# A change to a kernel

A Trainium2 kernel in raw Bass. Each change is traced through the code before it is run; then its result is given, and at the end why.

## The inputs

From the reference program:

~~~python
kernel_name = 'mk_seq_preln_d1_jaxref_r8_77fbf1'
_drawn_inputs = setup_inputs
def setup_inputs(seed: int=0):
    np.random.seed(seed)
    _w = jnp.asarray
    def _L0_attn_setup():
        import jax, jax.numpy as jnp
        import numpy as np
        N_HEADS = 16
        key = jax.random.key(seed)
        ks = jax.random.split(key, 9)
        B, S, D = (2, 256, 256)
        s = 0.02
        return {'X': jax.random.normal(ks[0], (B, S, D), jnp.float32), 'Wq': jax.random.normal(ks[1], (D, D), jnp.float32) * s, 'bq': jax.random.normal(ks[2], (D,), jnp.float32) * s, 'Wk': jax.random.normal(ks[3], (D, D), jnp.float32) * s, 'bk': jax.random.normal(ks[4], (D,), jnp.float32) * s, 'Wv': jax.random.normal(ks[5], (D, D), jnp.float32) * s, 'bv': jax.random.normal(ks[6], (D,), jnp.float32) * s, 'Wo': jax.random.normal(ks[7], (D, D), jnp.float32) * s, 'bo': jax.random.normal(ks[8], (D,), jnp.float32) * s}
    _L0_attn_in = _L0_attn_setup()
    def _L0_ffn_setup():
        import jax, jax.numpy as jnp
        import numpy as np
        K_TOP = 2
        key = jax.random.key(seed)
        k0, k1, k2 = jax.random.split(key, 3)
        B, S, D, E, F = (4, 256, 256, 8, 256)
        x = jax.random.normal(k0, (B, S, D), dtype=jnp.float32)
        Wr = jax.random.normal(k1, (D, E), dtype=jnp.float32) * 0.02
        We = jax.random.normal(k2, (E, D, F), dtype=jnp.float32) * 0.02
        be = jnp.zeros((E, F), dtype=jnp.float32)
        return {'x': x, 'Wr': Wr, 'We': We, 'be': be}
    _L0_ffn_in = _L0_ffn_setup()
    _d = {'L0_attn_X': _L0_attn_in['X'], 'L0_attn_Wq': _L0_attn_in['Wq'], 'L0_attn_bq': _L0_attn_in['bq'], 'L0_attn_Wk': _L0_attn_in['Wk'], 'L0_attn_bk': _L0_attn_in['bk'], 'L0_attn_Wv': _L0_attn_in['Wv'], 'L0_attn_bv': _L0_attn_in['bv'], 'L0_attn_Wo': _L0_attn_in['Wo'], 'L0_attn_bo': _L0_attn_in['bo'], 'L0_ffn_Wr': _L0_ffn_in['Wr'], 'L0_ffn_We': _L0_ffn_in['We'], 'L0_ffn_be': _L0_ffn_in['be']}
    _x0 = _d['L0_attn_X']
    _d['L0_attn_X'] = jax.random.normal(jax.random.fold_in(jax.random.key(seed), 1), (1, 2048, 256), dtype=_x0.dtype)
    del _x0
    return _d
def setup_inputs(seed=0):
    import zlib
    import numpy as np
    out = dict(_drawn_inputs(seed))
    spreads = {'L0_ffn_be': (0.0, 0.1)}
    factors = {'L0_attn_Wq': 8.0,
     'L0_attn_bq': 8.0,
     'L0_attn_Wk': 8.0,
     'L0_attn_bk': 8.0,
     'L0_attn_Wv': 4.347,
     'L0_attn_bv': 2.722}
    for name, (base, spread) in spreads.items():
        noise = np.random.default_rng([zlib.crc32(name.encode()), seed]).standard_normal(out[name].shape)
        drawn = base * np.exp(spread * noise) if base else spread * noise
        out[name] = jnp.asarray(drawn.astype(out[name].dtype))
    for name, factor in factors.items():
        out[name] = (out[name] * factor).astype(out[name].dtype)
    return out
~~~

## The kernel

This version passes the check below. Parts that the changes do not touch are left out, as marked.

~~~python
from contextlib import ExitStack
import concourse.bass as bass
from concourse import mybir
from concourse.alu_op_type import AluOpType as ALU
F32 = mybir.dt.float32
BF16 = mybir.dt.bfloat16
U32 = mybir.dt.uint32
ACT = mybir.ActivationFunctionType
AX = mybir.AxisListType
P = 128
S = 2048
D = 256
H = 16
DH = D // H
E = 8
F = 256
EPS = 1e-5
NEG = -1e30
FC = D // P
NT = S // P
CW = 512
NC = S // CW
TC = CW // P
HG = 4
NG = H // HG
Q_PARTS = (0, 0, 0, 1, 1, 2)
K_PARTS = (0, 1, 2, 0, 1, 0)
TERMS = len(Q_PARTS)
SR = TERMS * DH
SX = SR + 3
VW = 32
M_RING = 3
M_LAG = 12
# ... lines 34 to 39 left out
STREAM = max_stream()
SN = len(STREAM)
M_END = [max(i for i, m in enumerate(STREAM) if m[0] == "max" and m[1] == c) for c in range(NC)]
LEAD = 92
def m_free(i):
    return M_RING if i >= SN % M_RING else SN % M_RING
def m_width(m):
    if m[0] == "turn":
        return P
    _, c, t, _, kc = m
    return CW if kc < c else (t + 1) * P
STEPS = [(c, kt) for c in range(NC) for kt in range(TC * (c + 1))]
SS = len(STEPS)
C_END = [max(s for s, (c, _) in enumerate(STEPS) if c == cc) for cc in range(NC)]
PV_LAG = 2
P_SLOTS = 4
DIAGS = NC * TC
def diag(s):
    c, kt = STEPS[s]
    return kt - TC * c if kt >= TC * c else None
def step_off(s):
    return P * (diag(s) or 0)
# ... lines 62 to 65 left out
    out, at, m_cols, s_cols = [], 0, 0, 0
# ... lines 67 to 75 left out
BODY = body_stream()
def stream_place(i, following):
    return SN - LEAD + i if following else i - LEAD
TURNS_BEFORE = sum(m[0] == "turn" for m in STREAM[1 + M_LAG:LEAD])
def turn_number(place):
    return 1 + TURNS_BEFORE + sum(m[0] == "turn" for m in (STREAM[LEAD:] + STREAM[:LEAD])[:place])
def build_program(nc, X, WqT, WkT, WvT, WoT, bq, bk, bv, bo, Wr, We, be, ident, trimask, out):
    ctx = ExitStack()
    with ctx:
        def sb(name, shape, dt=F32):
            return ctx.enter_context(nc.sbuf_tensor(name, shape, dt))
        def sem(name):
            return ctx.enter_context(nc.semaphore(name))
        qk_d = nc.dram_tensor("qk_parts", [2, 3, D, S], BF16, kind="Internal").ap()
        num_d = nc.dram_tensor("attn_num", [D, S], F32, kind="Internal").ap()
        den_d = nc.dram_tensor("attn_den", [H, S], F32, kind="Internal").ap()
        rden_d = nc.dram_tensor("attn_rden", [H, S], F32, kind="Internal").ap()
        x_sb = sb("x_sb", [P, NT, D])
        wq, wk, wv, wo = (sb(n, [P, FC, D]) for n in ("wq", "wk", "wv", "wo"))
# ... lines 95 to 97 left out
        bv_sb = sb("bv_sb", [P, D])
        bo_sb = sb("bo_sb", [P, D])
        bqk = sb("bqk", [P, 2, FC])
        bqk_half = sb("bqk_half", [P, 2, FC])
        id_f = sb("id_f", [P, P])
        id_b = sb("id_b", [P, P], BF16)
        tri = sb("tri", [P, CW])
        iota = sb("iota", [P, E])
        parts = sb("parts", [P, 2, 3, CW], BF16)
        V = sb("V", [P, NT, D])
        Vg = [sb(f"Vg{b}", [P, NT, HG, VW]) for b in range(2)]
        Qo = [sb(f"Qo{b}", [P, NC, HG, CW], BF16) for b in range(2)]
        Ko = [sb(f"Ko{b}", [P, HG, S], BF16) for b in range(2)]
# ... lines 111 to 116 left out
        mparts = sb("mparts", [P, 2, 5, HG * TC], BF16)
        mT = sb("mT", [3 * HG * TC, 2, P], BF16)
        st6 = sb("st6", [P, TC, 6])
        mv = sb("mv", [P, TC, 2])
        ve = sb("ve", [P, TC])
        rs = sb("rs", [P, TC])
        ta = sb("ta", [P, TC])
        neg_half = sb("neg_half", [P, TC])
        tb = sb("tb", [P, TC])
# ... lines 126 to 141 left out
        xh = q1f[:, 0:2 * TC * D].rearrange("p (b t d) -> p b t d", b=2, t=TC)
# ... lines 143 to 147 left out
        at = pr[:, 4096:5120].rearrange("p (f w) -> p f w", f=FC)
        xh2 = pr[:, 5120:6144].rearrange("p (t d) -> p t d", t=TC)
        xT2 = pr[:, 6144:8192].rearrange("p (b f w) -> p b f w", b=2, f=FC)
        yb = V[:, 0:2 * TC, :].rearrange("p (b t) d -> p b t d", b=2)
        ST = [ctx.enter_context(nc.psum_tensor(f"ST{i}", [P, 2, CW], F32)) for i in range(2)]
        MB = [ctx.enter_context(nc.psum_tensor(f"MB{i}", [P, CW], F32)) for i in range(M_RING)]
        OB = ctx.enter_context(nc.psum_tensor("OB", [P, CW], F32))
        PB = [OB, MB[2]]
        ring4 = [ST[0][:, 0, :], ST[0][:, 1, :], ST[1][:, 0, :], ST[1][:, 1, :]]
        x_loaded = [sem(f"x_loaded{c}") for c in range(NC)]
        w_loaded, v_loaded, e_loaded = sem("w_loaded"), sem("v_loaded"), sem("e_loaded")
        consts_ready = sem("consts_ready")
        var_ready, rsqrt_ready = sem("var_ready"), sem("rsqrt_ready")
        ln_step = sem("ln_step")
        xh_ready = sem("xh_ready")
        pro_ready, pro_done = sem("pro_ready"), sem("pro_done")
        bias_ready = sem("bias_ready")
        qf_ready, high_ready, rest_ready, mid_ready, low_ready = (
            sem(n) for n in ("qf_ready", "high_ready", "rest_ready", "mid_ready", "low_ready"))
        parts_stored = [sem(f"parts_stored{i}") for i in range(2)]
        v_biased = sem("v_biased")
        vg_set, vg_ready = sem("vg_set"), sem("vg_ready")
        ones_ready, ones_copied = sem("ones_ready"), sem("ones_copied")
        xb_ready = sem("xb_ready")
        first_ops = [sem(f"first_ops{c}") for c in range(NC)]
        ops_loaded = [sem(f"ops_loaded{b}") for b in range(2)]
        m_ready, m_done = sem("m_ready"), sem("m_done")
# ... lines 175 to 185 left out
        xh2_ready, xt2_psum, xt2_ready = sem("xh2_ready"), sem("xt2_psum"), sem("xt2_ready")
# ... lines 187 to 189 left out
        gt_psum, gt_ready, gb_ready, yb_ready = sem("gt_psum"), sem("gt_ready"), sem("gb_ready"), sem("yb_ready")
        y_stored = [sem(f"y_stored{i}") for i in range(2)]
        dve_passed, pool_passed, sp_passed = sem("dve_passed"), sem("pool_passed"), sem("sp_passed")
        PRO_F1 = 4 * NC
        TURN0 = SN - LEAD
        def phase1_order():
            out = [("T", 0, 0), ("T", 0, 1)]
            for c in range(NC):
                if c + 1 < NC:
                    out += [("T", c + 1, 0), ("T", c + 1, 1)]
                out += [("QK", c, 0, 0), ("QK", c, 0, 1)]
            return out
        PHASE2 = [("V", i) for i in range(NT // 2)] + [("QK", c, 1, s) for c in range(NC) for s in range(2)]
        PRO = phase1_order() + PHASE2
        M_CHUNK_START = [0] + [e + 1 for e in M_END[:-1]]
        block = ctx.enter_context(nc.Block())
        @block.sync
        def _(sp):
            xv = X.rearrange("(c t p) d -> c p t d", t=TC, p=P)
            def load_x(c):
                sp.dma_start(x_sb[:, TC * c:TC * (c + 1), :], xv[c]).then_inc(x_loaded[c], 16)
            for i in range(2):
                sp.sem_inc(o_stored[i], 16)
            load_x(0)
            sp.dma_start(id_f[:, :], ident).then_inc(w_loaded, 16)
            sp.dma_start(wq[:, :, :], WqT.rearrange("(a p) n -> p a n", p=P)).then_inc(w_loaded, 16)
            sp.dma_start(wk[:, :, :], WkT.rearrange("(a p) n -> p a n", p=P)).then_inc(w_loaded, 16)
            for side, b in enumerate((bq, bk)):
                sp.dma_start(bqk[:, side, :], b.rearrange("(a p) -> p a", p=P),
                             allow_slow_non_contiguous=True).then_inc(w_loaded, 16)
            for c in range(1, NC):
                load_x(c)
            sp.dma_start(tri[:, :], trimask).then_inc(v_loaded, 16)
            sp.dma_start(wv[:, :, :], WvT.rearrange("(a p) n -> p a n", p=P)).then_inc(v_loaded, 16)
            sp.dma_start(bv_sb[:, :], bv.partition_broadcast(P)).then_inc(v_loaded, 16)
            sp.dma_start(bo_sb[:, :], bo.partition_broadcast(P)).then_inc(v_loaded, 16)
            def store_parts(v, c, f, side):
                sp.wait_ge(low_ready, v + 1)
                dst = qk_d[side, :, P * f:P * (f + 1), CW * c:CW * (c + 1)].rearrange("a f q -> f a q")
                sp.dma_start(dst, parts[:, v % 2, :, :]).then_inc(parts_stored[v % 2], 16)
            for c in range(NC):
                for side in range(2):
                    store_parts(2 * c + side, c, 0, side)
                sp.wait_ge(parts_stored[0], 16 * (c + 1))
                sp.wait_ge(parts_stored[1], 16 * (c + 1))
                for n in range(TERMS):
                    rows = slice(DH * n, DH * (n + 1))
                    cols = slice(CW * c, CW * (c + 1))
                    sp.dma_start(Qo[0][rows, c, :, :], qk_d[0, Q_PARTS[n], 0:HG * DH, cols]
                                 .rearrange("(j d) q -> d j q", d=DH)).then_inc(first_ops[c], 16)
                    sp.dma_start(Ko[0][rows, :, cols], qk_d[1, K_PARTS[n], 0:HG * DH, cols]
                                 .rearrange("(j d) q -> d j q", d=DH)).then_inc(first_ops[c], 16)
            def load_group(b, row):
                for n in range(TERMS):
# ... lines 244 to 249 left out
                    sp.dma_start(Ko[b][rows, :, :], src.rearrange("(j d) q -> d j q", d=DH))\
                      .then_inc(ops_loaded[b], 16)
            def place_row(b, c, slot, m_seen):
                sp.wait_ge(m_done, m_seen)
                for n in range(3):
                    sp.dma_start(Qo[b][SR + n:SR + n + 1, c, :, :], mT[HG * TC * n:HG * TC * (n + 1), slot, :])\
                      .then_inc(mrow[slot], 16)
            turn_at = {i: m[1] for i, m in enumerate(STREAM[:LEAD]) if m[0] == "turn" and i > M_LAG}
            turns = sorted(turn_at.items())
            v = 2 * NC
            for c in range(NC):
                for side in range(2):
                    store_parts(v, c, 1, side)
                    v += 1
                if c < len(turns):
                    i, ch = turns[c]
                    place_row(0, ch, (ch + 1) % 2, i + 1)
            sp.dma_start(wo[:, :, :], WoT.rearrange("(a p) n -> p a n", p=P)).then_inc(e_loaded, 16)
            sp.dma_start(wr_sb[:, :, :], Wr.rearrange("(a p) e -> p a e", p=P)).then_inc(e_loaded, 16)
            for e in range(E):
                sp.dma_start(we_sb[:, :, F * e:F * (e + 1)], We[e].rearrange("(a p) f -> p a f", p=P))\
                  .then_inc(e_loaded, 16)
            sp.dma_start(be_sb[:, :], be).then_inc(e_loaded, 16)
            sp.wait_ge(parts_stored[0], 16 * 2 * NC)
            sp.wait_ge(parts_stored[1], 16 * 2 * NC)
            sp.wait_ge(st_ready, 1)
            sp.wait_ge(ones_ready, 1)
            sp.dma_start(Ko[1][SR:SX, :, :], Ko[0][SR:SX, :, :]).then_inc(ones_copied, 16)
            with sp.Fori(0, NG // 2) as it:
                for u in range(2):
                    m_base = LEAD + SN * (2 * it + u)
                    sp.wait_ge(st_ready, (2 * it + u) * (2 * SS) + 1)
                    sp.sem_inc(sp_passed, 1)
                    load_group(1 - u, (2 * it + 1) * (HG * DH) if u == 0 else (1 - it) * (2 * HG * DH))
# ... lines 284 to 334 left out
        def _(pe):
            def stream_entry(i, b, n, turn):
                m = STREAM[i]
                if not (isinstance(n, int) and n < M_RING):
                    pe.wait_ge(m_done, n + 1 - m_free(i))
                bank = MB[i % M_RING]
                if m[0] == "turn":
                    if not (isinstance(turn, int) and turn == 0):
                        pe.wait_ge(mparts_ready, turn)
                    slot = (m[1] + 1) % 2
                    nc.tensor.transpose(bank[0:5 * HG * TC, 0:P // 2].bitcast(BF16),
                                        mparts[:, slot, :, :].rearrange("p a m -> p (a m)"), id_b[:, :])\
                      .then_inc(m_ready, 1)
                    return
                _, c, t, j, kc = m
                w = m_width(m)
                nc.tensor.matmul(bank[:, 0:w], Qo[b][0:SR, c, j, P * t:P * (t + 1)],
                                 Ko[b][0:SR, j, CW * kc:CW * kc + w], start=True, stop=True).then_inc(m_ready, 1)
            def pro_bank(n, item):
                if n >= 4:
                    pe.wait_ge(pro_done, n - 3)
                bank = ring4[n % 4]
                if item[0] == "T":
                    _, c, f = item
                    if f == 0:
                        pe.wait_ge(xh_ready, c + 1)
                    for t in range(TC):
                        last = nc.tensor.transpose(bank[:, P * t:P * (t + 1)], xh[:, c % 2, t, P * f:P * (f + 1)],
                                                   id_f[:, :])
                elif item[0] == "QK":
                    _, c, f, side = item
                    pe.wait_ge(pro_done, 1 + PRO.index(("T", c, 1)))
                    for a in range(FC):
                        last = nc.tensor.matmul(bank, (wq, wk)[side][:, a, P * f:P * (f + 1)],
                                                xT[:, a, CW * c:CW * (c + 1)], start=(a == 0), stop=(a == FC - 1))
                else:
                    if item[1] == 0:
                        pe.wait_ge(v_loaded, 64)
                    for t in range(2):
                        kt = 2 * item[1] + t
                        for a in range(FC):
                            last = nc.tensor.matmul(bank[:, D * t:D * (t + 1)], xT[:, a, P * kt:P * (kt + 1)],
                                                    wv[:, a, :], start=(a == 0), stop=(a == FC - 1))
                last.then_inc(pro_ready, 1)
            pe.sem_inc(pv_done, P_SLOTS)
            pe.wait_ge(w_loaded, 80)
            for n in range(PRO_F1):
                pro_bank(n, PRO[n])
            pe.wait_ge(consts_ready, 2)
            n = PRO_F1
            turns = 0
            for i in range(LEAD):
                for c in range(NC):
                    if i == M_CHUNK_START[c]:
                        pe.wait_ge(first_ops[c], 16 * 2 * TERMS)
                stream_entry(i, 0, i, turns)
                turns += STREAM[i][0] == "turn"
                while n < len(PRO) and (n - PRO_F1) * LEAD < (i + 1) * len(PHASE2):
                    pro_bank(n, PRO[n])
                    n += 1
            pe.wait_ge(pro_done, len(PRO))
            with pe.Fori(0, NG // 2) as it:
                for u in range(2):
                    g = 2 * it + u
                    m_base = LEAD + SN * g
                    def scores(s, j, u=u, g=g, it=it):
                        c, kt = STEPS[s]
                        w = CW - step_off(s)
# ... lines 403 to 412 left out
                    def values(s, u=u, g=g, it=it):
# ... lines 414 to 421 left out
                        for j in range(HG):
                            last = nc.tensor.matmul(
                                OB[32 * j:32 * j + VW, CW - w:CW], Vg[u][:, kt, j, :],
                                probs[:, s % P_SLOTS, j, 0:w], start=(kt == 0), stop=(kt == TC * (c + 1) - 1),
                                tile_position=(0, 32 * j))
                        last.then_inc(pv_done, 1)
                    pe.wait_ge(vg_ready, g + 1)
                    pe.wait_ge((ones_ready, ones_copied)[u], (1, 16)[u])
                    for s in range(SS):
                        between = [[] for _ in range(HG + 1)]
                        for k, entry in enumerate(BODY[s]):
# ... lines 433 to 522 left out
        def _(act):
            act.sem_inc(exp_done, 2)
            act.sem_inc(o_out, 1)
            act.wait_ge(bias_ready, 1)
            v = 0
            pending = None
            def middle(v):
                act.wait_ge(rest_ready, v + 1)
                nc.scalar.activation(parts[:, v % 2, 1, :], r1[:, v % 2, :], ACT.Copy).then_inc(mid_ready, 1)
            for n, item in enumerate(PRO):
                act.wait_ge(pro_ready, n + 1)
                bank = ring4[n % 4]
                if item[0] == "T":
# ... lines 536 to 586 left out
        def _(dve):
            steps = [0]
            def link(ins):
                steps[0] += 1
                ins.then_inc(ln_step, 1)
                dve.wait_ge(ln_step, steps[0])
            norms = [0]
            def normalise(tile, put, done):
                for t in range(TC):
                    last = nc.vector.bn_stats(st6[:, t, :], tile(t))
                    if t < TC - 1:
                        steps[0] += 1
                        last.then_inc(ln_step, 1)
                link(last)
                for t in range(TC):
                    last = nc.vector.bn_aggr(mv[:, t, :], st6[:, t, :])
                    if t < TC - 1:
                        steps[0] += 1
                        last.then_inc(ln_step, 1)
                link(last)
                nc.vector.tensor_scalar(ve[:, :], mv[:, :, 1], EPS, None, ALU.add).then_inc(var_ready, 1)
                norms[0] += 1
                dve.wait_ge(rsqrt_ready, norms[0])
                link(nc.vector.scalar_tensor_tensor(ta[:, :], rs[:, :], -0.5, rs[:, :], ALU.mult, ALU.mult))
                link(nc.vector.tensor_tensor(tb[:, :], ta[:, :], ve[:, :], ALU.mult))
                link(nc.vector.scalar_tensor_tensor(ta[:, :], tb[:, :], 1.5, rs[:, :], ALU.add, ALU.mult))
                for t in range(TC):
                    last = nc.vector.tensor_scalar(put(t), tile(t), mv[:, t, 0:1], ta[:, t:t + 1],
                                                   ALU.subtract, ALU.mult)
                    if t < TC - 1:
                        steps[0] += 1
                        last.then_inc(ln_step, 1)
                last.then_inc(done, 1)
            def stream_entry(i, n, mrow_seen):
                m = STREAM[i]
                bank = MB[i % M_RING]
                dve.wait_ge(m_ready, n + 1)
                if m[0] == "turn":
                    slot = (m[1] + 1) % 2
                    if mrow_seen is not None:
                        dve.wait_ge(mrow[slot], mrow_seen)
                    nc.vector.tensor_copy(mT[:, slot, :], bank[0:3 * HG * TC, 0:P // 2].bitcast(BF16))\
                      .then_inc(m_done, 1)
                    return
                _, c, t, j, kc = m
                w = m_width(m)
                if kc < c:
                    nc.vector.tensor_reduce(pm[:, c, TC * j + t, kc:kc + 1], bank[:, 0:w], AX.X, ALU.max)\
                      .then_inc(m_done, 1)
                else:
                    if not (isinstance(n, int) and n < M_RING):
                        dve.wait_ge(m_done, n + 1 - m_free(i))
                    dve.sem_inc(dve_passed, 1)
                    nc.vector.tensor_tensor_reduce(
                        out=junk[:, i % M_RING, 0:w], in0=bank[:, 0:w], in1=tri[:, CW - w:CW], scale=1.0, scalar=NEG,
                        op0=ALU.add, op1=ALU.max, accum_out=pm[:, c, TC * j + t, kc:kc + 1]).then_inc(m_done, 1)
            def fold(c, n):
                dve.wait_ge(m_done, n + 1)
                nc.vector.tensor_reduce(mr[:, :], pm[:, c, :, :], AX.X, ALU.max, negate=True).then_inc(folded, 1)
            dve.wait_ge(w_loaded, 80)
            nc.vector.tensor_copy(id_b[:, :], id_f[:, :]).then_inc(consts_ready, 1)
            nc.vector.tensor_scalar(bqk_half[:, :, :], bqk[:, :, :], 0.5, None, ALU.mult).then_inc(bias_ready, 1)
            nc.vector.memset(mparts[:, :, :, :], 0.0).then_inc(consts_ready, 1)
            link(nc.vector.memset(pm[:, :, :, :], NEG))
            for c in range(NC):
                dve.wait_ge(x_loaded[c], 16)
                if c >= 2:
                    dve.wait_ge(pro_ready, 1 + PRO.index(("T", c - 2, 1)))
                normalise(lambda t: x_sb[:, TC * c + t, :], lambda t: xh[:, c % 2, t, :], xh_ready)
            dve.wait_ge(v_loaded, 64)
            for i in range(LEAD):
                stream_entry(i, i, None)
                if i in M_END:
# ... lines 660 to 682 left out
            def residual(c):
                for h in range(2):
                    dve.wait_ge(wo_ready, 2 * c + h + 1)
                    rows = x_sb[:, TC * c + 2 * h:TC * c + 2 * h + 2, :].rearrange("p t d -> p (t d)")
                    nc.vector.tensor_tensor(rows, PB[h][:, :], rows, ALU.add).then_inc(x1_ready, 1)
                dve.wait_ge(x1_ready, 2 * (c + 1))
                if c >= 1:
                    dve.wait_ge(xt2_psum, 2 * c)
                normalise(lambda t: x_sb[:, TC * c + t, :], lambda t: xh2[:, t, :], xh2_ready)
            def route(c):
                dve.wait_ge(lg_ready, c + 1)
                nc.vector.tensor_copy(lg[:, :, :], MB[0][:, 0:TC * E].rearrange("p (t e) -> p t e", e=E))\
                  .then_inc(lg_read, 1)
                dve.wait_ge(lg_read, c + 1)
                for t in range(TC):
                    link(nc.vector.max(top[:, t, :], lg[:, t, :]))
                for t in range(TC):
                    link(nc.vector.max_index(idx[:, t, :], top[:, t, :], lg[:, t, :]))
                nc.vector.tensor_tensor(gd[:, :], top[:, :, 1], top[:, :, 0], ALU.subtract).then_inc(gd_ready, 1)
                link(nc.vector.tensor_copy(idf[:, :, :], idx[:, :, 0:2]))
                dve.wait_ge(ge_ready, c + 1)
                link(nc.vector.tensor_scalar(gs[:, :], ge[:, :], 1.0, None, ALU.add))
                link(nc.vector.reciprocal(gw[:, :, 0], gs[:, :]))
                link(nc.vector.tensor_tensor(gw[:, :, 1], gw[:, :, 0], ge[:, :], ALU.mult))
                for t in range(TC):
                    for n, dst in ((0, g1), (1, g2)):
                        steps[0] += 1
                        nc.vector.tensor_scalar(dst[:, t, :], iota[:, :], idf[:, t, n:n + 1], gw[:, t, n:n + 1],
                                                ALU.is_equal, ALU.mult).then_inc(ln_step, 1)
                dve.wait_ge(ln_step, steps[0])
                nc.vector.tensor_tensor(gates[:, c % 2, :, :], g1[:, :, :], g2[:, :, :], ALU.add)\
                  .then_inc(gates_ready, 1)
                dve.wait_ge(gates_ready, c + 1)
# ... lines 716 to 726 left out
            def combine(c, t):
                y = yb[:, c % 2, t, :]
                for e2 in range(E // 2):
                    n = (TC * c + t) * (E // 2) + e2
                    dve.wait_ge(ex_ready, n + 1)
                    for h in range(2):
# ... lines 733 to 738 left out
                        else:
                            ins.then_inc(ex_done, 1)
                            dve.wait_ge(ex_done, n + 1)
            attn(0)
            dve.wait_ge(xb_ready, NC)
            residual(0)
            route(0)
            for c in range(NC):
                more = c + 1 < NC
# ... lines 748 to 759 left out
        def _(pool):
            steps = [0]
            def link(ins):
                steps[0] += 1
                ins.then_inc(vg_set, 1)
                pool.wait_ge(vg_set, steps[0])
            def split_maxima(c, number):
                split = mparts[:, (c + 1) % 2, :, :]
                pool.wait_ge(folded, number)
                pool.sem_inc(pool_passed, 1)
                def step(k, ins):
                    ins.then_inc(mpost_step, 1)
                    pool.wait_ge(mpost_step, (number - 1) * 3 + k)
                    pool.sem_inc(pool_passed, 1)
                step(1, nc.gpsimd.tensor_copy(split[:, 0, :], mr[:, :]))
                step(2, nc.gpsimd.tensor_tensor(mx[:, :], mr[:, :], split[:, 0, :], ALU.subtract))
                step(3, nc.gpsimd.tensor_copy(split[:, 1, :], mx[:, :]))
                nc.gpsimd.tensor_tensor(split[:, 2, :], mx[:, :], split[:, 1, :], ALU.subtract)\
                    .then_inc(mparts_ready, 1)
            def split_pair(v):
                for k in (v, v + 1):
                    pool.wait_ge(high_ready, k + 1)
                    nc.gpsimd.tensor_tensor(r1[:, k % 2, :], qf[:, k % 2, :], parts[:, k % 2, 0, :], ALU.subtract)\
                        .then_inc(rest_ready, 1)
                for k in (v, v + 1):
                    pool.wait_ge(mid_ready, k + 1)
                    nc.gpsimd.tensor_tensor(parts[:, k % 2, 2, :], r1[:, k % 2, :], parts[:, k % 2, 1, :],
                                            ALU.subtract).then_inc(low_ready, 1)
            def bias_values(k):
                pool.wait_ge(pro_done, PRO_F1 + 2 * (k + 1))
                rows = V[:, TC * k:TC * (k + 1), :]
                nc.gpsimd.tensor_tensor(rows, rows, bv_sb[:, :].unsqueeze(1).broadcast_to([P, TC, D]), ALU.add)\
                    .then_inc(v_biased, 1)
            def copy_values(b, col):
                src = V[:, :, bass.ds(col, HG * DH)].rearrange("p k (j d) -> p k j d", d=DH)
                pool.sem_inc(pool_passed, 1)
                nc.gpsimd.tensor_copy(Vg[b][:, :, :, 0:DH], src).then_inc(vg_ready, 1)
            nc.gpsimd.memset(Ko[0][SR:SX, :, :], 1.0).then_inc(ones_ready, 1)
            pool.wait_ge(ones_ready, 1)
            for e in range(E):
                steps[0] += 1
                nc.gpsimd.memset(iota[:, e:e + 1], float(e)).then_inc(vg_set, 1)
            for b in range(2):
                link(nc.gpsimd.memset(Vg[b][:, :, :, DH:VW], 0.0))
                link(nc.gpsimd.memset(Vg[b][:, :, :, DH:DH + 1], 1.0))
            link(nc.gpsimd.memset(neg_half[:, :], -0.5))
            norms = [0]
            def rsqrt():
                norms[0] += 1
                pool.wait_ge(var_ready, norms[0])
                nc.gpsimd.tensor_tensor(rs[:, :], ve[:, :], neg_half[:, :], ALU.pow).then_inc(rsqrt_ready, 1)
            rsqrt()
            rsqrt()
            for c in range(NC):
                split_pair(2 * c)
                if c + 2 < NC:
                    rsqrt()
            pool.wait_ge(v_loaded, 64)
            bias_values(0)
            bias_values(1)
            split_maxima(0, 1)
            bias_values(2)
            bias_values(3)
            pool.wait_ge(v_biased, NC)
            copy_values(0, 0)
            split_pair(2 * NC)
            split_maxima(1, 2)
            for c in range(1, NC):
                split_pair(2 * NC + 2 * c)
            for c in range(NC):
                rows = x_sb[:, TC * c:TC * (c + 1), :]
                pool.wait_ge(xh_ready, c + 1)
                nc.gpsimd.tensor_tensor(rows, rows, bo_sb[:, :].unsqueeze(1).broadcast_to([P, TC, D]), ALU.add)\
                    .then_inc(xb_ready, 1)
            with pool.Fori(0, NG // 2) as it:
                for u in range(2):
                    g = 2 * it + u
                    m_base = LEAD + SN * g
                    pool.wait_ge(pv_done, P_SLOTS + SS * g)
                    pool.sem_inc(pool_passed, 1)
                    copy_values(1 - u, (2 * it + 1) * (HG * DH) if u == 0 else (1 - it) * (2 * HG * DH))
                    for s in range(SS):
                        c, _ = STEPS[s]
                        if diag(s) is not None:
                            pool.wait_ge(exp_done, g * (2 * SS) + (2 * s + 4))
                            pool.sem_inc(pool_passed, 1)
                            block_ = probs[:, s % P_SLOTS, :, 0:P]
# ... lines 847 to 850 left out
                            if i in M_END:
                                place = stream_place(i, following)
                                split_maxima(M_END.index(i), NC * g + turn_number(place))
            for c in range(NC):
                rsqrt()
def kernel(L0_attn_X, L0_attn_Wq, L0_attn_bq, L0_attn_Wk, L0_attn_bk, L0_attn_Wv, L0_attn_bv, L0_attn_Wo, L0_attn_bo,
           L0_ffn_Wr, L0_ffn_We, L0_ffn_be):
    import numpy as np
    import concourse.bacc as bacc
    from concourse.bass_utils import run_bass_kernel_spmd
    def lay(a):
        return np.ascontiguousarray(a)
# ... lines 863 to 873 left out
    for name, a in arrays.items():
        feed["in_" + name] = a
        args[name] = nc.dram_tensor("in_" + name, a.shape, mybir.dt.from_np(a.dtype), kind="ExternalInput").ap()
    shape, dtype = (S, D), np.dtype("float32")
    out = nc.dram_tensor("out_y", shape, mybir.dt.from_np(dtype), kind="ExternalOutput").ap()
# ... lines 879 to 882 left out
~~~

## The check

Each version is built for the chip and then run in the instruction-level simulator with its race detector on. The run must end, and the outputs must be finite and agree with the reference within bounds. A version can fail by a data race, a semaphore race, a deadlock, NaN or inf, wrong values, a read of memory that it has not written, or a refusal by the build. The simulator fills memory that was never written with NaN and refuses most reads of bytes that still belong to an earlier tile.

## Change 1, to the kernel above

~~~diff
--- before.py
+++ after.py
@@ -103,6 +103,7 @@
         id_b = sb("id_b", [P, P], BF16)
         tri = sb("tri", [P, CW])
         iota = sb("iota", [P, E])
+        ones = sb("ones", [3, CW], BF16)
         parts = sb("parts", [P, 2, 3, CW], BF16)
         V = sb("V", [P, NT, D])
         Vg = [sb(f"Vg{b}", [P, NT, HG, VW]) for b in range(2)]
@@ -117,9 +118,9 @@
         mparts = sb("mparts", [P, 2, 5, HG * TC], BF16)
         mT = sb("mT", [3 * HG * TC, 2, P], BF16)
         st6 = sb("st6", [P, TC, 6])
-        mv = sb("mv", [P, TC, 2])
-        ve = sb("ve", [P, TC])
-        rs = sb("rs", [P, TC])
+        mv = sb("mv", [P, 2, TC, 2])
+        ve = sb("ve", [P, 2, TC])
+        rs = sb("rs", [P, 2, TC])
         ta = sb("ta", [P, TC])
         neg_half = sb("neg_half", [P, TC])
         tb = sb("tb", [P, TC])
@@ -155,7 +156,8 @@
         PB = [OB, MB[2]]
         ring4 = [ST[0][:, 0, :], ST[0][:, 1, :], ST[1][:, 0, :], ST[1][:, 1, :]]
         x_loaded = [sem(f"x_loaded{c}") for c in range(NC)]
-        w_loaded, v_loaded, e_loaded = sem("w_loaded"), sem("v_loaded"), sem("e_loaded")
+        id_loaded, w_loaded, v_loaded, e_loaded = sem("id_loaded"), sem("w_loaded"), sem("v_loaded"), sem("e_loaded")
+        tri_loaded, biases_loaded = sem("tri_loaded"), sem("biases_loaded")
         consts_ready = sem("consts_ready")
         var_ready, rsqrt_ready = sem("var_ready"), sem("rsqrt_ready")
         ln_step = sem("ln_step")
@@ -165,10 +167,9 @@
         qf_ready, high_ready, rest_ready, mid_ready, low_ready = (
             sem(n) for n in ("qf_ready", "high_ready", "rest_ready", "mid_ready", "low_ready"))
         parts_stored = [sem(f"parts_stored{i}") for i in range(2)]
-        v_biased = sem("v_biased")
         vg_set, vg_ready = sem("vg_set"), sem("vg_ready")
-        ones_ready, ones_copied = sem("ones_ready"), sem("ones_copied")
-        xb_ready = sem("xb_ready")
+        ones_ready, ones_placed = sem("ones_ready"), [sem(f"ones_placed{b}") for b in range(2)]
+        xb_ready, iota_ready = sem("xb_ready"), sem("iota_ready")
         first_ops = [sem(f"first_ops{c}") for c in range(NC)]
         ops_loaded = [sem(f"ops_loaded{b}") for b in range(2)]
         m_ready, m_done = sem("m_ready"), sem("m_done")
@@ -190,17 +191,23 @@
         gt_psum, gt_ready, gb_ready, yb_ready = sem("gt_psum"), sem("gt_ready"), sem("gb_ready"), sem("yb_ready")
         y_stored = [sem(f"y_stored{i}") for i in range(2)]
         dve_passed, pool_passed, sp_passed = sem("dve_passed"), sem("pool_passed"), sem("sp_passed")
-        PRO_F1 = 4 * NC
-        TURN0 = SN - LEAD
-        def phase1_order():
-            out = [("T", 0, 0), ("T", 0, 1)]
-            for c in range(NC):
-                if c + 1 < NC:
-                    out += [("T", c + 1, 0), ("T", c + 1, 1)]
-                out += [("QK", c, 0, 0), ("QK", c, 0, 1)]
-            return out
-        PHASE2 = [("V", i) for i in range(NT // 2)] + [("QK", c, 1, s) for c in range(NC) for s in range(2)]
-        PRO = phase1_order() + PHASE2
+        def prologue_plan():
+            def qk(c, f):
+                return [("QK", c, f, side) for side in range(2)]
+            def t(c):
+                return [("T", c, f) for f in range(FC)]
+            head = t(0) + t(1) + qk(0, 0) + [("V", 0)] + t(2) + qk(1, 0) + [("V", 1)] + t(3) + qk(2, 0) + [("V", 2)]
+            rest = qk(3, 0) + [("V", 3), ("V", 4)] + qk(0, 1) + [("V", 5)] + qk(1, 1) + [("V", 6)] + qk(2, 1)\
+                + [("V", 7)] + qk(3, 1)
+            plan, at = list(head), 0
+            for n in range(LEAD):
+                while at < len(rest) and at * LEAD <= n * len(rest):
+                    plan.append(rest[at])
+                    at += 1
+                plan.append(("M", n))
+            return plan
+        PLAN = prologue_plan()
+        PRO = [item for item in PLAN if item[0] != "M"]
         M_CHUNK_START = [0] + [e + 1 for e in M_END[:-1]]
         block = ctx.enter_context(nc.Block())
         @block.sync
@@ -211,25 +218,24 @@
             for i in range(2):
                 sp.sem_inc(o_stored[i], 16)
             load_x(0)
-            sp.dma_start(id_f[:, :], ident).then_inc(w_loaded, 16)
+            sp.dma_start(id_f[:, :], ident).then_inc(id_loaded, 16)
             sp.dma_start(wq[:, :, :], WqT.rearrange("(a p) n -> p a n", p=P)).then_inc(w_loaded, 16)
             sp.dma_start(wk[:, :, :], WkT.rearrange("(a p) n -> p a n", p=P)).then_inc(w_loaded, 16)
+            load_x(1)
             for side, b in enumerate((bq, bk)):
                 sp.dma_start(bqk[:, side, :], b.rearrange("(a p) -> p a", p=P),
                              allow_slow_non_contiguous=True).then_inc(w_loaded, 16)
-            for c in range(1, NC):
+            sp.dma_start(wv[:, :, :], WvT.rearrange("(a p) n -> p a n", p=P)).then_inc(v_loaded, 16)
+            for c in range(2, NC):
                 load_x(c)
-            sp.dma_start(tri[:, :], trimask).then_inc(v_loaded, 16)
-            sp.dma_start(wv[:, :, :], WvT.rearrange("(a p) n -> p a n", p=P)).then_inc(v_loaded, 16)
-            sp.dma_start(bv_sb[:, :], bv.partition_broadcast(P)).then_inc(v_loaded, 16)
-            sp.dma_start(bo_sb[:, :], bo.partition_broadcast(P)).then_inc(v_loaded, 16)
+            sp.dma_start(tri[:, :], trimask).then_inc(tri_loaded, 16)
+            sp.dma_start(bv_sb[:, :], bv.partition_broadcast(P)).then_inc(biases_loaded, 16)
+            sp.dma_start(bo_sb[:, :], bo.partition_broadcast(P)).then_inc(biases_loaded, 16)
             def store_parts(v, c, f, side):
                 sp.wait_ge(low_ready, v + 1)
                 dst = qk_d[side, :, P * f:P * (f + 1), CW * c:CW * (c + 1)].rearrange("a f q -> f a q")
                 sp.dma_start(dst, parts[:, v % 2, :, :]).then_inc(parts_stored[v % 2], 16)
-            for c in range(NC):
-                for side in range(2):
-                    store_parts(2 * c + side, c, 0, side)
+            def load_first(c):
                 sp.wait_ge(parts_stored[0], 16 * (c + 1))
                 sp.wait_ge(parts_stored[1], 16 * (c + 1))
                 for n in range(TERMS):
@@ -254,16 +260,22 @@
                 for n in range(3):
                     sp.dma_start(Qo[b][SR + n:SR + n + 1, c, :, :], mT[HG * TC * n:HG * TC * (n + 1), slot, :])\
                       .then_inc(mrow[slot], 16)
-            turn_at = {i: m[1] for i, m in enumerate(STREAM[:LEAD]) if m[0] == "turn" and i > M_LAG}
-            turns = sorted(turn_at.items())
-            v = 2 * NC
-            for c in range(NC):
-                for side in range(2):
-                    store_parts(v, c, 1, side)
+            def place_ones(b):
+                sp.wait_ge(ones_ready, 1)
+                sp.dma_start(Ko[b][SR:SX, :, :].rearrange("p j (r w) -> p (j r) w", w=CW),
+                             ones[:, :].unsqueeze(1).broadcast_to([3, HG * NC, CW])).then_inc(ones_placed[b], 16)
+            v = 0
+            for item in PLAN:
+                if item[0] == "QK":
+                    _, c, f, side = item
+                    store_parts(v, c, f, side)
+                    if f == 0 and side == 1:
+                        load_first(c)
                     v += 1
-                if c < len(turns):
-                    i, ch = turns[c]
-                    place_row(0, ch, (ch + 1) % 2, i + 1)
+                elif item[0] == "M" and STREAM[item[1]][0] == "turn" and item[1] > M_LAG:
+                    c = STREAM[item[1]][1]
+                    place_row(0, c, (c + 1) % 2, item[1] + 1)
+            place_ones(0)
             sp.dma_start(wo[:, :, :], WoT.rearrange("(a p) n -> p a n", p=P)).then_inc(e_loaded, 16)
             sp.dma_start(wr_sb[:, :, :], Wr.rearrange("(a p) e -> p a e", p=P)).then_inc(e_loaded, 16)
             for e in range(E):
@@ -273,8 +285,7 @@
             sp.wait_ge(parts_stored[0], 16 * 2 * NC)
             sp.wait_ge(parts_stored[1], 16 * 2 * NC)
             sp.wait_ge(st_ready, 1)
-            sp.wait_ge(ones_ready, 1)
-            sp.dma_start(Ko[1][SR:SX, :, :], Ko[0][SR:SX, :, :]).then_inc(ones_copied, 16)
+            place_ones(1)
             with sp.Fori(0, NG // 2) as it:
                 for u in range(2):
                     m_base = LEAD + SN * (2 * it + u)
@@ -369,7 +380,8 @@
                                                 xT[:, a, CW * c:CW * (c + 1)], start=(a == 0), stop=(a == FC - 1))
                 else:
                     if item[1] == 0:
-                        pe.wait_ge(v_loaded, 64)
+                        pe.wait_ge(v_loaded, 16)
+                    pe.wait_ge(pro_done, 1 + PRO.index(("T", 2 * item[1] // TC, 1)))
                     for t in range(2):
                         kt = 2 * item[1] + t
                         for a in range(FC):
@@ -377,21 +389,22 @@
                                                     wv[:, a, :], start=(a == 0), stop=(a == FC - 1))
                 last.then_inc(pro_ready, 1)
             pe.sem_inc(pv_done, P_SLOTS)
-            pe.wait_ge(w_loaded, 80)
-            for n in range(PRO_F1):
-                pro_bank(n, PRO[n])
-            pe.wait_ge(consts_ready, 2)
-            n = PRO_F1
-            turns = 0
-            for i in range(LEAD):
-                for c in range(NC):
-                    if i == M_CHUNK_START[c]:
-                        pe.wait_ge(first_ops[c], 16 * 2 * TERMS)
+            pe.wait_ge(id_loaded, 16)
+            n = turns = 0
+            for item in PLAN:
+                if item[0] != "M":
+                    if item == ("QK", 0, 0, 0):
+                        pe.wait_ge(w_loaded, 64)
+                    pro_bank(n, item)
+                    n += 1
+                    continue
+                i = item[1]
+                if i == 0:
+                    pe.wait_ge(consts_ready, 2)
+                if i in M_CHUNK_START:
+                    pe.wait_ge(first_ops[M_CHUNK_START.index(i)], 16 * 2 * TERMS)
                 stream_entry(i, 0, i, turns)
                 turns += STREAM[i][0] == "turn"
-                while n < len(PRO) and (n - PRO_F1) * LEAD < (i + 1) * len(PHASE2):
-                    pro_bank(n, PRO[n])
-                    n += 1
             pe.wait_ge(pro_done, len(PRO))
             with pe.Fori(0, NG // 2) as it:
                 for u in range(2):
@@ -426,7 +439,7 @@
                                 tile_position=(0, 32 * j))
                         last.then_inc(pv_done, 1)
                     pe.wait_ge(vg_ready, g + 1)
-                    pe.wait_ge((ones_ready, ones_copied)[u], (1, 16)[u])
+                    pe.wait_ge(ones_placed[u], 16)
                     for s in range(SS):
                         between = [[] for _ in range(HG + 1)]
                         for k, entry in enumerate(BODY[s]):
@@ -523,6 +536,8 @@
         def _(act):
             act.sem_inc(exp_done, 2)
             act.sem_inc(o_out, 1)
+            act.wait_ge(w_loaded, 64)
+            nc.scalar.activation(bqk_half[:, :, :], bqk[:, :, :], ACT.Copy, scale=0.5).then_inc(bias_ready, 1)
             act.wait_ge(bias_ready, 1)
             v = 0
             pending = None
@@ -590,8 +605,7 @@
                 steps[0] += 1
                 ins.then_inc(ln_step, 1)
                 dve.wait_ge(ln_step, steps[0])
-            norms = [0]
-            def normalise(tile, put, done):
+            def moments(n, tile):
                 for t in range(TC):
                     last = nc.vector.bn_stats(st6[:, t, :], tile(t))
                     if t < TC - 1:
@@ -599,19 +613,21 @@
                         last.then_inc(ln_step, 1)
                 link(last)
                 for t in range(TC):
-                    last = nc.vector.bn_aggr(mv[:, t, :], st6[:, t, :])
+                    last = nc.vector.bn_aggr(mv[:, n % 2, t, :], st6[:, t, :])
                     if t < TC - 1:
                         steps[0] += 1
                         last.then_inc(ln_step, 1)
                 link(last)
-                nc.vector.tensor_scalar(ve[:, :], mv[:, :, 1], EPS, None, ALU.add).then_inc(var_ready, 1)
-                norms[0] += 1
-                dve.wait_ge(rsqrt_ready, norms[0])
-                link(nc.vector.scalar_tensor_tensor(ta[:, :], rs[:, :], -0.5, rs[:, :], ALU.mult, ALU.mult))
-                link(nc.vector.tensor_tensor(tb[:, :], ta[:, :], ve[:, :], ALU.mult))
-                link(nc.vector.scalar_tensor_tensor(ta[:, :], tb[:, :], 1.5, rs[:, :], ALU.add, ALU.mult))
+                nc.vector.tensor_scalar(ve[:, n % 2, :], mv[:, n % 2, :, 1], EPS, None, ALU.add).then_inc(var_ready, 1)
+            def scale(n, tile, put, done):
+                dve.wait_ge(var_ready, n + 1)
+                dve.wait_ge(rsqrt_ready, n + 1)
+                r = rs[:, n % 2, :]
+                link(nc.vector.scalar_tensor_tensor(ta[:, :], r, -0.5, r, ALU.mult, ALU.mult))
+                link(nc.vector.tensor_tensor(tb[:, :], ta[:, :], ve[:, n % 2, :], ALU.mult))
+                link(nc.vector.scalar_tensor_tensor(ta[:, :], tb[:, :], 1.5, r, ALU.add, ALU.mult))
                 for t in range(TC):
-                    last = nc.vector.tensor_scalar(put(t), tile(t), mv[:, t, 0:1], ta[:, t:t + 1],
+                    last = nc.vector.tensor_scalar(put(t), tile(t), mv[:, n % 2, t, 0:1], ta[:, t:t + 1],
                                                    ALU.subtract, ALU.mult)
                     if t < TC - 1:
                         steps[0] += 1
@@ -643,17 +659,23 @@
             def fold(c, n):
                 dve.wait_ge(m_done, n + 1)
                 nc.vector.tensor_reduce(mr[:, :], pm[:, c, :, :], AX.X, ALU.max, negate=True).then_inc(folded, 1)
-            dve.wait_ge(w_loaded, 80)
+            def x_moments(c):
+                dve.wait_ge(x_loaded[c], 16)
+                moments(c, lambda t: x_sb[:, TC * c + t, :])
+            x_moments(0)
+            for c in range(NC):
+                if c >= 1:
+                    dve.wait_ge(xh_ready, c)
+                if c + 1 < NC:
+                    x_moments(c + 1)
+                if c >= 2:
+                    dve.wait_ge(pro_ready, 1 + PRO.index(("T", c - 2, 1)))
+                scale(c, lambda t: x_sb[:, TC * c + t, :], lambda t: xh[:, c % 2, t, :], xh_ready)
+            dve.wait_ge(id_loaded, 16)
             nc.vector.tensor_copy(id_b[:, :], id_f[:, :]).then_inc(consts_ready, 1)
-            nc.vector.tensor_scalar(bqk_half[:, :, :], bqk[:, :, :], 0.5, None, ALU.mult).then_inc(bias_ready, 1)
             nc.vector.memset(mparts[:, :, :, :], 0.0).then_inc(consts_ready, 1)
             link(nc.vector.memset(pm[:, :, :, :], NEG))
-            for c in range(NC):
-                dve.wait_ge(x_loaded[c], 16)
-                if c >= 2:
-                    dve.wait_ge(pro_ready, 1 + PRO.index(("T", c - 2, 1)))
-                normalise(lambda t: x_sb[:, TC * c + t, :], lambda t: xh[:, c % 2, t, :], xh_ready)
-            dve.wait_ge(v_loaded, 64)
+            dve.wait_ge(tri_loaded, 16)
             for i in range(LEAD):
                 stream_entry(i, i, None)
                 if i in M_END:
@@ -688,7 +710,8 @@
                 dve.wait_ge(x1_ready, 2 * (c + 1))
                 if c >= 1:
                     dve.wait_ge(xt2_psum, 2 * c)
-                normalise(lambda t: x_sb[:, TC * c + t, :], lambda t: xh2[:, t, :], xh2_ready)
+                moments(NC + c, lambda t: x_sb[:, TC * c + t, :])
+                scale(NC + c, lambda t: x_sb[:, TC * c + t, :], lambda t: xh2[:, t, :], xh2_ready)
             def route(c):
                 dve.wait_ge(lg_ready, c + 1)
                 nc.vector.tensor_copy(lg[:, :, :], MB[0][:, 0:TC * E].rearrange("p (t e) -> p t e", e=E))\
@@ -741,6 +764,7 @@
                             dve.wait_ge(ex_done, n + 1)
             attn(0)
             dve.wait_ge(xb_ready, NC)
+            dve.wait_ge(iota_ready, E)
             residual(0)
             route(0)
             for c in range(NC):
@@ -785,59 +809,43 @@
                     pool.wait_ge(mid_ready, k + 1)
                     nc.gpsimd.tensor_tensor(parts[:, k % 2, 2, :], r1[:, k % 2, :], parts[:, k % 2, 1, :],
                                             ALU.subtract).then_inc(low_ready, 1)
-            def bias_values(k):
-                pool.wait_ge(pro_done, PRO_F1 + 2 * (k + 1))
-                rows = V[:, TC * k:TC * (k + 1), :]
-                nc.gpsimd.tensor_tensor(rows, rows, bv_sb[:, :].unsqueeze(1).broadcast_to([P, TC, D]), ALU.add)\
-                    .then_inc(v_biased, 1)
-            def copy_values(b, col):
+            def place_values(b, col):
                 src = V[:, :, bass.ds(col, HG * DH)].rearrange("p k (j d) -> p k j d", d=DH)
+                bias = bv_sb[:, bass.ds(col, HG * DH)].rearrange("p (j d) -> p j d", d=DH)\
+                    .unsqueeze(1).broadcast_to([P, NT, HG, DH])
                 pool.sem_inc(pool_passed, 1)
-                nc.gpsimd.tensor_copy(Vg[b][:, :, :, 0:DH], src).then_inc(vg_ready, 1)
-            nc.gpsimd.memset(Ko[0][SR:SX, :, :], 1.0).then_inc(ones_ready, 1)
-            pool.wait_ge(ones_ready, 1)
-            for e in range(E):
-                steps[0] += 1
-                nc.gpsimd.memset(iota[:, e:e + 1], float(e)).then_inc(vg_set, 1)
-            for b in range(2):
-                link(nc.gpsimd.memset(Vg[b][:, :, :, DH:VW], 0.0))
-                link(nc.gpsimd.memset(Vg[b][:, :, :, DH:DH + 1], 1.0))
+                nc.gpsimd.tensor_tensor(Vg[b][:, :, :, 0:DH], src, bias, ALU.add).then_inc(vg_ready, 1)
             link(nc.gpsimd.memset(neg_half[:, :], -0.5))
-            norms = [0]
-            def rsqrt():
-                norms[0] += 1
-                pool.wait_ge(var_ready, norms[0])
-                nc.gpsimd.tensor_tensor(rs[:, :], ve[:, :], neg_half[:, :], ALU.pow).then_inc(rsqrt_ready, 1)
-            rsqrt()
-            rsqrt()
+            def rsqrt(n):
+                pool.wait_ge(var_ready, n + 1)
+                nc.gpsimd.tensor_tensor(rs[:, n % 2, :], ve[:, n % 2, :], neg_half[:, :], ALU.pow)\
+                    .then_inc(rsqrt_ready, 1)
             for c in range(NC):
-                split_pair(2 * c)
-                if c + 2 < NC:
-                    rsqrt()
-            pool.wait_ge(v_loaded, 64)
-            bias_values(0)
-            bias_values(1)
-            split_maxima(0, 1)
-            bias_values(2)
-            bias_values(3)
-            pool.wait_ge(v_biased, NC)
-            copy_values(0, 0)
-            split_pair(2 * NC)
-            split_maxima(1, 2)
-            for c in range(1, NC):
-                split_pair(2 * NC + 2 * c)
-            for c in range(NC):
-                rows = x_sb[:, TC * c:TC * (c + 1), :]
-                pool.wait_ge(xh_ready, c + 1)
-                nc.gpsimd.tensor_tensor(rows, rows, bo_sb[:, :].unsqueeze(1).broadcast_to([P, TC, D]), ALU.add)\
-                    .then_inc(xb_ready, 1)
+                rsqrt(c)
+            v = maxima = 0
+            for item in PLAN:
+                if item[0] == "QK" and item[3] == 1:
+                    split_pair(v)
+                    v += 2
+                    if v == 2:
+                        for b in range(2):
+                            link(nc.gpsimd.memset(Vg[b][:, :, :, DH:VW], 0.0))
+                            link(nc.gpsimd.memset(Vg[b][:, :, :, DH:DH + 1], 1.0))
+                        nc.gpsimd.memset(ones[:, :], 1.0).then_inc(ones_ready, 1)
+                elif item == ("V", NT // 2 - 1):
+                    pool.wait_ge(biases_loaded, 32)
+                    pool.wait_ge(pro_done, 1 + PRO.index(item))
+                    place_values(0, 0)
+                elif item[0] == "M" and item[1] in M_END:
+                    maxima += 1
+                    split_maxima(M_END.index(item[1]), maxima)
             with pool.Fori(0, NG // 2) as it:
                 for u in range(2):
                     g = 2 * it + u
                     m_base = LEAD + SN * g
                     pool.wait_ge(pv_done, P_SLOTS + SS * g)
                     pool.sem_inc(pool_passed, 1)
-                    copy_values(1 - u, (2 * it + 1) * (HG * DH) if u == 0 else (1 - it) * (2 * HG * DH))
+                    place_values(1 - u, (2 * it + 1) * (HG * DH) if u == 0 else (1 - it) * (2 * HG * DH))
                     for s in range(SS):
                         c, _ = STEPS[s]
                         if diag(s) is not None:
@@ -851,8 +859,16 @@
                             if i in M_END:
                                 place = stream_place(i, following)
                                 split_maxima(M_END.index(i), NC * g + turn_number(place))
+            pool.wait_ge(xh_ready, NC)
             for c in range(NC):
-                rsqrt()
+                rows = x_sb[:, TC * c:TC * (c + 1), :]
+                nc.gpsimd.tensor_tensor(rows, rows, bo_sb[:, :].unsqueeze(1).broadcast_to([P, TC, D]), ALU.add)\
+                    .then_inc(xb_ready, 1)
+                if c == 0:
+                    for e in range(E):
+                        nc.gpsimd.memset(iota[:, e:e + 1], float(e)).then_inc(iota_ready, 1)
+            for c in range(NC):
+                rsqrt(NC + c)
 def kernel(L0_attn_X, L0_attn_Wq, L0_attn_bq, L0_attn_Wk, L0_attn_bk, L0_attn_Wv, L0_attn_bv, L0_attn_Wo, L0_attn_bo,
            L0_ffn_Wr, L0_ffn_We, L0_ffn_be):
     import numpy as np
~~~

### Trace

1. Hunks in order.
- Adds SBUF `ones` [3, 512] bf16.
- `mv`, `ve`, `rs` gain a slot axis `n % 2`.
- New semaphores `id_loaded`, `tri_loaded`, `biases_loaded`, `ones_placed[b]`, `iota_ready`; `v_biased`, `ones_copied` go.
- `PLAN` replaces `PRO_F1`, `TURN0`, `PHASE2`; `PRO` is reordered (`ring4[n % 4]`).
- SP: loads regrouped; stores, `load_first`, `place_row` follow `PLAN`; `place_ones(b)` writes `Ko[b][96:99]`.
- PE: new waits for V items; prologue follows `PLAN`; main loop waits on `ones_placed[u]`.
- ACT: computes `bqk_half`.
- DVE: `normalise` becomes `moments` and `scale`; constants move later; waits on `tri_loaded`, `iota_ready`.
- Pool: `place_values` adds `bv`; `rsqrt(n)`; `PLAN` loop; `bo` add and `iota` move after the `Fori`.

2. Left out and not guessed at: `max_stream`, the ACT `PRO` loop body, `load_group`, `scores`, the DVE stream loop's tail. Any use of the removed `TURN0` there cannot be seen.

3. DMA counts. `w_loaded`: wq, wk, two `bqk` = 64; PE and ACT wait for 64. `v_loaded`: wv only, 16. `biases_loaded`: 32, awaited by Pool at V7, ahead of every `bv_sb` and `bo_sb` read. `id_loaded` 16 is awaited by PE and DVE, `tri_loaded` 16 by DVE. The Trainium skill, "DMA: Bandwidth & Descriptors", warns that a partial count on a shared semaphore does not say which bytes landed; each wait here is for the full total.

4. Plan. Head indices 0–16: T0(0,1), T1(2,3), QK00(4,5), V0(6), T2(7,8), QK10(9,10), V1(11), T3(12,13), QK20(14,15), V2(16). `rest` has 15 items, so `PRO` has 32, as before (16 + 16). Item `at` precedes M entry ceil(92·at/15): QK300@0, QK301@7, V3@13, V4@19, QK010@25, QK011@31, V5@37, QK110@43, QK111@50, V6@56, QK210@62, QK211@68, V7@74, QK310@80, QK311@86. All 15 are placed before 92. QK items come in order v = 0..15, f=0 first, sides paired, so `16 * (c + 1)` in `load_first` and `16 * 2 * NC` still match.

5. DVE slots. Order: moments0, moments1, scale0, [xh≥1] moments2, scale1, [xh≥2] moments3, scale2, [xh≥3] scale3. Does moments2 overwrite slot 0 under its readers? `dve.wait_ge(xh_ready, c)` follows scale0's last instruction, and scale0 waited for `rsqrt_ready` ≥ 1, so Pool's read of `ve` slot 0 is complete. Pool's `rsqrt(2)` writes `rs` slot 0 after `var_ready` ≥ 3, posted after scale0's linked reads. `rsqrt(3)` needs `var_ready` 4, after xh≥2. `st6` reuse is closed by `link(last)` after `bn_aggr`. The `ta` rewrite in scale c follows xh≥c.

6. Head progress. Pool runs `rsqrt(0..3)` before any `split_pair`. `rsqrt(3)` needs moments3, which needs scale1, which has no PE wait. scale2 needs `pro_ready` ≥ 2, scale3 `pro_ready` ≥ 4; T1 needs xh≥2. PE's T3 (n=12) needs xh≥4 and `pro_done` ≥ 9. None of these waits back on Pool, so the chain resolves. ACT now waits for `w_loaded` 64 first, a plain DMA.

7. V items. `pe.wait_ge(pro_done, 1 + PRO.index(("T", 2 * item[1] // TC, 1)))`: V0 (kt 0,1) and V1 (kt 2,3) need T0, value 2; V2, V3 need T1, value 4; V6, V7 (kt 12..15) need T3, value 14. Each T item is earlier in `PLAN`, and the columns `P * kt` lie in that chunk.

8. Stream positions. From `m_width` and the tuple `(_, c, t, j, kc)`, chunk c has 16(c+1) max entries, ending near 16, 48, 96 plus turns. With `M_LAG = 12` the turns fall near 28 and 61, which agrees with the old code's two `split_maxima` calls and with only `M_END[0]`, `M_END[1]` lying below 92. Chunk starts: 0, about 16, about 49; all three need `load_first` 0..2, which SP issues from head items.

9. Cross-engine cycle in the M phase? Pool's `split_pair(v)` needs `mid_ready` ≥ v+2. ACT keeps a `pending` value, so `middle` may be deferred to a later `PRO` item; the deciding lines are left out. Taking deferral to the next item: pair 6 (plan position 7) needs V3@13; `split_maxima(0)` (≈15) is needed by the turn at ≈28, later. Pair 8 (31) needs V5@37; `split_maxima(1)` (≈48) is needed at ≈61. Pair 10 (50) comes after `split_maxima(1)` in Pool's order and needs V6@56. PE reaches those items without help from later Pool work: its waits are `pro_done`, `consts_ready`, `m_done`, `first_ops`, `mparts_ready`. On SP, store 8 (25) needs `low_ready` 9, hence pair 8, hence PE at 37; `place_row` for chunk 0 is delayed, but `stream_entry(i, i, None)` has no `mrow` wait and the two turns use slots 1 and 0. No printed cycle forms.

10. `place_values(0, 0)` at V7: `pool.wait_ge(pro_done, 1 + PRO.index(item))` = 30 covers all eight V items. PE reaches V7@74 needing `pro_done` 26, from items before it. `Vg` columns 16..31 are set at v == 2 with `link`, before `vg_ready` 1, and are disjoint from columns 0..15. V now stays unbiased and each group adds `bv_sb[:, col:col+64]` once; operands are SBUF fp32, [128, 16, 4, 16].

11. `ones`. Pool writes it, `ones_ready` = 1, SP waits for it in `place_ones`. Destination: `Ko` rows 96..98, free (4, 2048) viewed as (16, 512), strides 2048 and 512 merge; source [3, 16, 512] with step 0, both bf16, no cast. The same DMA page allows a repeating source, and each destination element is named once. Max-stream matmuls read `Ko[b][0:SR]` only; readers of the ones in rows 96..98 come after `pe.wait_ge(ones_placed[u], 16)`. `place_ones(1)` follows `st_ready` ≥ 1, which of the two `ones_placed` semaphores needs only `ones_placed[0]`, issued earlier. The removed Pool waits on `v_loaded` and `v_biased` guarded reads now covered by steps 3 and 10.

12. `bqk_half`. ACT reads `bqk` after `w_loaded` 64, then waits for `bias_ready` 1 before using the result. Copy with an immediate scale on SBUF fp32 is an ordinary ACTIVATE. `id_b` and `mparts` come before `consts_ready` 2, awaited by PE at M0; DVE reaches them after scale3.

13. Tail. Pool adds `bo` to `x_sb` after `xh_ready` ≥ 4, which covers all DVE reads; DVE waits for `xb_ready` 4 and `iota_ready` 8, neither depending on DVE's tail work. `residual(c)` uses n = 4+c: `var_ready` and `rsqrt_ready` reach 5..8. moments(4+c) rewrites a slot last read two norms back, with linked steps between; `ta` likewise, behind `xt2_psum` ≥ 2c. `ones` adds 1 KiB and the slots tens of bytes; the total cannot be formed.

14. Weighing. No printed line gives a certain fault. The riskiest new access is the slot-0 rewrite in moments2, closed by `dve.wait_ge(xh_ready, c)`; next is PE's read of DMA-placed ones, closed by `ones_placed[u]`. The remaining doubt lies in the unseen ACT and stream lines against the new order. The version is forecast to pass.

Verdict before the run: it passes the check (chance of passing: 62 in 100).

### Result

The version passed the check.

## Why change 1 passed

A near version failed with a data race:

~~~text
RaceCondition: Single-core race (core 0)
WRITE(ta) without proper synchronization with prior op READ(ta) which is DVE instruction #54, but this WRITE is only synchronized with DVE instructions through #53.
Prior Instruction I-5496 : DVE TensorScalarPtr wait:S[ln_step]>=47 out=[dt.float32@Qo1_set:[[4096, 128], [1, 256]]] in=[dt.float32@x_sb_set+2048:[[4096, 128], [1, 256]], dt.float32@mv_set:[[16, 128], [1, 1]], dt.float32@ta_set:[[4, 128], [1, 1]]] op0=AluOpType.subtract reverse0=False op1=AluOpType.mult reverse1=False apply_transpose=False is_tensor_scalar_addr=False is_scalar_tensor_tensor=False is_tensor_tensor_scan=False negate_second_output=False  update:S[ln_step]++1
[cut]
~~~

From that version to this one:

~~~diff
--- before.py
+++ after.py
@@ -665,4 +665,6 @@
             x_moments(0)
             for c in range(NC):
+                if c >= 1:
+                    dve.wait_ge(xh_ready, c)
                 if c + 1 < NC:
                     x_moments(c + 1)
~~~

The most fragile place is the new DVE prologue loop, where `scale(c)` now follows `scale(c-1)` with no Pool round trip tied to the earlier instructions. `scale` ends with four `tensor_scalar` instructions that read `ta` as a pointer scalar. The first three increment `ln_step` and the last increments `xh_ready`; none is waited on inside `scale`. The next `scale` opens by writing `ta`.

For c = 1 and 2 the `link` waits in `x_moments(c + 1)` cover at least the first three readers. For c = 3 no `x_moments` runs, and `var_ready`, `rsqrt_ready` ≥ 4 stem from moments3, issued before scale2.

The near version's message fits this. `x_sb_set+2048` is tile 8, so c = 2, t = 0. `ln_step>=47` is the count after scale2's third `link`: 8+8+6+8+6+8+3. With 9 DVE instructions per `moments` and 7 per `scale`, #53 is scale2's third linked instruction (9+9+7+9+7+9+3) and #54 is this reader. The message as cut does not name the writer, but the next write of `ta` after #54 is scale3's first `scalar_tensor_tensor`, whose waits reach no further than #53.

`dve.wait_ge(xh_ready, c)` makes scale3 wait for scale2's last instruction, which closes it. The rule comes from the message: on DVE, a same-engine write after a read needs synchronization that reaches the reading instruction, by a wait or an explicit drain. In the original kernel the `link` waits and the `var_ready`/`rsqrt_ready` round trip of the next `normalise` stood between. The Trainium skill ("VectorE: DVE Perf Modes") measures a same-engine read-after-write hazard only, so harm on a chip is not run.

The trace in hindsight. Step 5 decided it: it found `dve.wait_ge(xh_ready, c)` and stated that the `ta` rewrite in scale c follows that wait. Step 14 named the right line but ranked the slot-0 rewrite in moments2 as the main risk; the near run tripped on `ta` at the last trip, where no `x_moments` intervenes. Two sentences are wrong as written, without changing the verdict. Step 6 says that none of its waits goes back to Pool, but T3 needs `xh_ready` ≥ 4, hence scale3 and Pool's `rsqrt(3)`; that forms no cycle, and the `pro_done` ≥ 9 wait rested on ACT's left-out lines. Step 13's "`ta` likewise" is wrong on distance: `ta` has no slots and was last read one norm back, and the `link` waits in `moments` order its rewrite. Steps 8 and 9 rested on left-out lines (`max_stream`, the ACT `PRO` loop body), with guessed turn positions and deferral; step 11's `st_ready` claim rested on `scores`. The pass settles, for the simulator, that no cycle forms, that the removed `TURN0` breaks nothing, and that the broadcast DMA builds.

To carry over. When a same-engine routine is split and pipelined, run the last trip by hand: an `if c + 1 < NC` can drop the waits that ordered a shared scratch tile such as `ta`. Check that its next writer comes after a wait or an explicit drain that covers its last reader.
